# First raw-Bass version of fused layernorm, cross-attention and top-2-of-8 expert FFN, with hand-written semaphores on five engines

A Trainium2 kernel in raw Bass, reviewed for correctness before it was run.

## The reference

~~~python
import numpy as np
import jax
import jax.numpy as jnp
def _softmax(x, axis=-1):
    return jax.nn.softmax(x, axis=axis)
def _gelu(x):
    return jax.nn.gelu(x, approximate=True)
def _silu(x):
    return jax.nn.silu(x)
def _sigmoid(x):
    return jax.nn.sigmoid(x)
def _layernorm(x, axis=-1, eps=1e-05):
    m = jnp.mean(x, axis=axis, keepdims=True)
    v = jnp.var(x, axis=axis, keepdims=True)
    return (x - m) / jnp.sqrt(v + eps)
def _scatter_add(tgt, idx, src, axis=0):
    return tgt.at[idx].add(src)
def _segment_sum(src, seg, n):
    return jax.ops.segment_sum(src, seg, n)
kernel_name = 'mk_xattn_ffn_d1_seqx_r4_8e2e26'
def setup_inputs(seed: int=0):
    np.random.seed(seed)
    _w = jnp.asarray
    def _rec_inputs():
        import jax
        import jax.numpy as jnp
        _rk = jax.random.key(seed)
        x = -0.0003929 + 0.9999 * jax.random.normal(jax.random.fold_in(_rk, 1), (4, 512, 256), jnp.float32)
        _lenS = 512 - jax.random.randint(jax.random.fold_in(_rk, 7), (4,), 0, max(1, 512 // 4) + 1, jnp.int32)
        _lenS2 = 512 - jax.random.randint(jax.random.fold_in(_rk, 8), (4,), 0, max(1, 512 // 4) + 1, jnp.int32)
        _ctx_768P = jax.random.normal(jax.random.fold_in(_rk, 11), (4, 16, 192), jnp.float32)
        _ctx_768c = jax.random.dirichlet(jax.random.fold_in(_rk, 511), 0.3 * jnp.ones((16,), jnp.float32), (4, 512))
        _ctx_768t = jnp.einsum('bsk,bkd->bsd', _ctx_768c, _ctx_768P)
        _ctx_768t = _ctx_768t * jax.lax.rsqrt(jnp.mean(jnp.square(_ctx_768t)) + 1e-12) * 0.953939
        ctx_768 = -7.36909e-05 + 0.999899 * (_ctx_768t + 0.3 * jax.random.normal(jax.random.fold_in(_rk, 611), (4, 512, 192), jnp.float32))
        return (x, ctx_768)
    x, ctx_768 = _rec_inputs()
    def _L0_xattn_setup():
        import jax, jax.numpy as jnp
        import numpy as np
        IMG_DIM, TXT_DIM, HID = (256, 192, 256)
        B, LQ, LK = (8, 512, 512)
        key = jax.random.key(seed)
        ks = jax.random.split(key, 8)
        s_img = 1.0 / np.sqrt(IMG_DIM)
        s_txt = 1.0 / np.sqrt(TXT_DIM)
        return {'image_features': jax.random.normal(ks[0], (B, LQ, IMG_DIM), jnp.float32), 'text_features': jax.random.normal(ks[1], (B, LK, TXT_DIM), jnp.float32), 'Wq': jax.random.uniform(ks[2], (IMG_DIM, HID), jnp.float32, -s_img, s_img), 'bq': jax.random.uniform(ks[3], (HID,), jnp.float32, -s_img, s_img), 'Wk': jax.random.uniform(ks[4], (TXT_DIM, HID), jnp.float32, -s_txt, s_txt), 'bk': jax.random.uniform(ks[5], (HID,), jnp.float32, -s_txt, s_txt), 'Wv': jax.random.uniform(ks[6], (TXT_DIM, HID), jnp.float32, -s_txt, s_txt), 'bv': jax.random.uniform(ks[7], (HID,), jnp.float32, -s_txt, s_txt)}
    _L0_xattn_all = _L0_xattn_setup()
    _L0_xattn_in = {k: v for k, v in _L0_xattn_all.items() if k in ('Wq', 'bq', 'Wk', 'bk', 'Wv', 'bv')}
    del _L0_xattn_all
    def _L0_ffn_setup():
        import jax, jax.numpy as jnp
        import numpy as np
        B, S, H, M, E, K = (4, 512, 256, 1024, 8, 2)
        key = jax.random.key(seed)
        ks = jax.random.split(key, 6)
        x = jax.random.normal(ks[0], (B, S, H), dtype=jnp.float32)
        Wr = jax.random.normal(ks[1], (E, H), dtype=jnp.float32) * (1.0 / np.sqrt(H))
        W1 = jax.random.normal(ks[2], (E, M, H), dtype=jnp.float32) * np.sqrt(2.0 / (H + M))
        b1 = jax.random.normal(ks[3], (E, M), dtype=jnp.float32) * 1e-06
        W2 = jax.random.normal(ks[4], (E, H, M), dtype=jnp.float32) * np.sqrt(2.0 / (H + M))
        b2 = jax.random.normal(ks[5], (E, H), dtype=jnp.float32) * 1e-06
        return {'x': x, 'Wr': Wr, 'W1': W1, 'b1': b1, 'W2': W2, 'b2': b2}
    _L0_ffn_all = _L0_ffn_setup()
    _L0_ffn_in = {k: v for k, v in _L0_ffn_all.items() if k in ('Wr', 'W1', 'b1', 'W2', 'b2')}
    del _L0_ffn_all
    return {'x': x, 'ctx_768': ctx_768, 'L0_xattn_Wq': _L0_xattn_in['Wq'], 'L0_xattn_bq': _L0_xattn_in['bq'], 'L0_xattn_Wk': _L0_xattn_in['Wk'], 'L0_xattn_bk': _L0_xattn_in['bk'], 'L0_xattn_Wv': _L0_xattn_in['Wv'], 'L0_xattn_bv': _L0_xattn_in['bv'], 'L0_ffn_Wr': _L0_ffn_in['Wr'], 'L0_ffn_W1': _L0_ffn_in['W1'], 'L0_ffn_b1': _L0_ffn_in['b1'], 'L0_ffn_W2': _L0_ffn_in['W2'], 'L0_ffn_b2': _L0_ffn_in['b2']}
def reference(x, ctx_768, L0_xattn_Wq, L0_xattn_bq, L0_xattn_Wk, L0_xattn_bk, L0_xattn_Wv, L0_xattn_bv, L0_ffn_Wr, L0_ffn_W1, L0_ffn_b1, L0_ffn_W2, L0_ffn_b2):
    import jax
    import jax.numpy as jnp
    def _L0_xattn_ref(image_features, text_features, Wq, bq, Wk, bk, Wv, bv):
        import jax, jax.numpy as jnp
        import numpy as np
        IMG_DIM, TXT_DIM, HID = (256, 192, 256)
        B, LQ, LK = (8, 512, 512)
        query = jnp.einsum('bqi,ih->bqh', image_features, Wq) + bq
        key = jnp.einsum('bkt,th->bkh', text_features, Wk) + bk
        value = jnp.einsum('bkt,th->bkh', text_features, Wv) + bv
        scale = 1.0 / jnp.sqrt(jnp.asarray(HID, query.dtype))
        scores = jnp.einsum('bqh,bkh->bqk', query, key) * scale
        weights = jax.nn.softmax(scores, axis=-1)
        attended = jnp.einsum('bqk,bkh->bqh', weights, value)
        return attended
    def _L0_ffn_ref(x, Wr, W1, b1, W2, b2):
        import jax, jax.numpy as jnp
        import numpy as np
        B, S, H, M, E, K = (4, 512, 256, 1024, 8, 2)
        logits = jnp.einsum('bsh,eh->bse', x, Wr)
        probs = jax.nn.softmax(logits, axis=-1)
        top_v, top_i = jax.lax.top_k(probs, K)
        top_v = top_v / jnp.sum(top_v, axis=-1, keepdims=True)
        out = jnp.zeros_like(x)
        for e in range(E):
            w_e = jnp.sum(jnp.where(top_i == e, top_v, 0.0), axis=-1)
            h = jnp.einsum('bsh,mh->bsm', x, W1[e]) + b1[e]
            h = jax.nn.gelu(h, approximate=False)
            y = jnp.einsum('bsm,hm->bsh', h, W2[e]) + b2[e]
            out = out + y * w_e[..., None]
        return out
    x = x + _L0_xattn_ref(_layernorm(x, axis=-1), ctx_768, L0_xattn_Wq, L0_xattn_bq, L0_xattn_Wk, L0_xattn_bk, L0_xattn_Wv, L0_xattn_bv)
    x = x + _L0_ffn_ref(_layernorm(x, axis=-1), L0_ffn_Wr, L0_ffn_W1, L0_ffn_b1, L0_ffn_W2, L0_ffn_b2)
    return x
_drawn_inputs = setup_inputs
def setup_inputs(seed=0):
    import zlib
    import numpy as np
    out = dict(_drawn_inputs(seed))
    spreads = {}
    factors = {'L0_xattn_bq': 4.631, 'L0_xattn_bk': 8.0, 'L0_ffn_b1': 8.0, 'L0_ffn_b2': 8.0}
    for name, (base, spread) in spreads.items():
        noise = np.random.default_rng([zlib.crc32(name.encode()), seed]).standard_normal(out[name].shape)
        drawn = base * np.exp(spread * noise) if base else spread * noise
        out[name] = jnp.asarray(drawn.astype(out[name].dtype))
    for name, factor in factors.items():
        out[name] = (out[name] * factor).astype(out[name].dtype)
    return out
~~~

## The kernel

A first version; none has passed the check yet.

The kernel runs the whole block in fp32. Per batch it does layernorm, Q/K/V projections, softmax attention and the residual add, then a second layernorm, router gates and eight dense experts weighted by those gates. Projections alternate between two PSUM banks through one numbered schedule, with ScalarE draining even uses and VectorE odd ones. Scores, transposes and outputs each have their own bank pair, so consecutive query tiles overlap. Inputs and expert weights are double-buffered, GpSimd computes the reciprocal square roots and the x + bv term, and `link` serialises dependent VectorE steps.

~~~python
from contextlib import ExitStack
import concourse.bass as bass
from concourse import mybir
F32 = mybir.dt.float32
ALU = mybir.AluOpType
ACT = mybir.ActivationFunctionType
AX = mybir.AxisListType
P = 128
B, LQ, D = 4, 512, 256
LK, TXT = 512, 192
E, M = 8, 1024
EPS = 1e-5
SCALE = float(D) ** -0.5
QT = LQ // P
KT = LK // P
NT = B * QT
DC = D // P
MC = M // P
TXT2 = TXT - P
def projection_order():
    order = []
    def keys_values(b):
        order.extend([("k", b, 0), ("k", b, 1)] + [("v", b, t) for t in range(KT)])
    def queries(b):
        order.extend([("xt", b, 0), ("xt", b, 1), ("q", b, 0), ("q", b, 1)])
    def route(b):
        order.extend([("x2t", b, 0), ("x2t", b, 1), ("logits", b, 0), ("none", b, 0)])
    for b in range(B):
        keys_values(b)
        if b:
            route(b - 1)
        queries(b)
    route(B - 1)
    return {use: n for n, use in enumerate(order)}
def build(nc, x, ctxT, Wq, bq, Wk, bk, Wv, bv, WrT, W1T, b1, W2T, b2, out):
    uses = projection_order()
    with ExitStack() as ctx:
        def sb(name, shape, dt=F32):
            return ctx.enter_context(nc.sbuf_tensor(name, shape, dt))
        def psum(name, shape, dt=F32):
            return ctx.enter_context(nc.psum_tensor(name, shape, dt))
        def sem(name):
            return ctx.enter_context(nc.semaphore(name))
        ident = sb("ident", [P, P])
        zero = sb("zero", [P, P])
        wq_sb = sb("wq_sb", [P, DC, D])
        wk_sb = sb("wk_sb", [P, 2, D])
        wv_sb = sb("wv_sb", [P, 2, D])
        wr_sb = sb("wr_sb", [P, DC, E])
        bq_sb = sb("bq_sb", [P, DC])
        bqs_sb = sb("bqs_sb", [P, DC])
        bk_sb = sb("bk_sb", [P, DC])
        bv_sb = sb("bv_sb", [P, D])
        half = sb("half", [P, NT])
        rank8 = sb("rank8", [P, QT, E])
        x_sb = sb("x_sb", [P, 2, QT, D])
        ctx_sb = sb("ctx_sb", [P, 2, 2, LK])
        xn = sb("xn", [P, QT, D])
        xnT = sb("xnT", [P, DC, LQ])
        kT = sb("kT", [P, DC, LK])
        qT = sb("qT", [P, DC, LQ])
        v_sb = sb("v_sb", [P, KT, D])
        probs = sb("probs", [P, 2, LK])
        probsT = sb("probsT", [P, 2, KT, P])
        xbv = sb("xbv", [P, QT, D])
        stats = sb("stats", [P, 2, NT, 6])
        mv = sb("mv", [P, 2, NT, 2])
        vare = sb("vare", [P, 2, NT])
        rstd = sb("rstd", [P, 2, NT])
        negmax = sb("negmax", [P, NT])
        rowsum = sb("rowsum", [P, NT])
        rowinv = sb("rowinv", [P, NT])
        acc = sb("acc", [P, NT, D])
        xn2 = sb("xn2", [P, QT, D])
        x2T = sb("x2T", [P, DC, NT * P])
        lg = sb("lg", [P, NT, E])
        ez = sb("ez", [P, NT, E])
        rt = sb("rt", [P, 8, QT, E])
        rc = sb("rc", [P, 12, QT])
        gates = sb("gates", [P, NT, E])
        w1_sb = sb("w1_sb", [P, 2, DC, M])
        w2_sb = sb("w2_sb", [P, 2, MC, D])
        b1_sb = sb("b1_sb", [P, E, MC])
        b2_sb = sb("b2_sb", [P, E, D])
        g_sb = sb("g_sb", [P, MC, LQ])
        yt = sb("yt", [P, 2, D])
        proj = [psum(f"proj{i}", [P, 512]) for i in range(2)]
        s_ps = [psum(f"s_ps{i}", [P, 512]) for i in range(2)]
        t_ps = [psum(f"t_ps{i}", [P, 512]) for i in range(2)]
        o_ps = [psum(f"o_ps{i}", [P, 512]) for i in range(2)]
        w_in = sem("w_in"); b_in = sem("b_in")
        x_in = [sem(f"x_in{i}") for i in range(2)]
        ctx_in = [sem(f"ctx_in{i}") for i in range(2)]
        consts = sem("consts")
        proj_full = sem("proj_full")
        proj_free = [sem("proj_free_act"), sem("proj_free_dve")]
        ln_var = sem("ln_var"); ln_rstd = sem("ln_rstd"); xn_ready = sem("xn_ready")
        ln2_var = sem("ln2_var"); ln2_rstd = sem("ln2_rstd"); xn2_ready = sem("xn2_ready")
        xbv_ready = sem("xbv_ready")
        s_full = sem("s_full"); max_ready = sem("max_ready"); p_ready = sem("p_ready")
        t_full = sem("t_full"); pt_ready = [sem("pt_act"), sem("pt_dve")]
        o_full = sem("o_full"); x2_ready = sem("x2_ready")
        lz_ready = sem("lz_ready"); ez_ready = sem("ez_ready")
        chain = sem("chain"); pchain = sem("pchain")
        w1_in = [sem(f"w1_in{i}") for i in range(2)]
        h_full = sem("h_full"); g_ready = sem("g_ready")
        y_full = sem("y_full"); y_added = sem("y_added")
        stored = sem("stored")
        block = ctx.enter_context(nc.Block())
        @block.sync
        def _(sp):
            for t, a in ((wk_sb, Wk), (wv_sb, Wv)):
                sp.dma_start(t[:, 0, :], a[0:P, :]).then_inc(w_in, 16)
                sp.dma_start(t[0:TXT2, 1, :], a[P:TXT, :]).then_inc(w_in, 16)
            for b in range(B):
                if b >= 2:
                    sp.wait_ge(proj_full, uses["v", b - 2, KT - 1] + 1)
                    sp.wait_ge(xn_ready, b - 1)
                    sp.wait_ge(xbv_ready, b - 1)
                sp.dma_start(ctx_sb[:, b % 2, 0, :], ctxT[b, 0:P, :]).then_inc(ctx_in[b % 2], 16)
                sp.dma_start(ctx_sb[0:TXT2, b % 2, 1, :], ctxT[b, P:TXT, :]).then_inc(ctx_in[b % 2], 16)
                sp.dma_start(x_sb[:, b % 2, :, :], x[b].rearrange("(t p) d -> p t d", p=P)).then_inc(x_in[b % 2], 16)
                if b == 0:
                    sp.dma_start(wq_sb[:], Wq.rearrange("(c p) n -> p c n", p=P)).then_inc(w_in, 16)
                    sp.dma_start(wr_sb[:], WrT.rearrange("(c p) n -> p c n", p=P)).then_inc(w_in, 16)
            for e in range(E):
                if e >= 2:
                    sp.wait_ge(y_full, (e - 1) * NT)
                sp.dma_start(w1_sb[:, e % 2, :, :], W1T[e].rearrange("(c p) m -> p c m", p=P)).then_inc(w1_in[e % 2], 16)
                sp.dma_start(w2_sb[:, e % 2, :, :], W2T[e].rearrange("(c p) d -> p c d", p=P)).then_inc(w1_in[e % 2], 16)
            sp.wait_ge(y_added, E * NT)
            sp.dma_start(out.rearrange("(t p) d -> p t d", p=P), acc[:]).then_inc(stored, 16)
            sp.wait_ge(stored, 16)
        @block.gpsimd
        def _(pool):
            nc.gpsimd.memset(zero[:], 0.0).then_inc(pchain, 1)
            nc.gpsimd.memset(half[:], -0.5).then_inc(consts, 1)
            pool.wait_ge(pchain, 1)
            nc.gpsimd.affine_select(out=ident[:], in_=zero[:], compare_op=ALU.not_equal, fill=1.0, base=0,
                                    pattern=[[-1, P]], channel_multiplier=1).then_inc(consts, 1)
            nc.gpsimd.iota(rank8[:], pattern=[[0, QT], [-1, E]], base=E, channel_multiplier=0,
                           allow_small_or_imprecise_dtypes=True).then_inc(consts, 1)
            pool.dma_start(bq_sb[:], bq).then_inc(b_in, 16)
            pool.dma_start(bk_sb[:], bk).then_inc(b_in, 16)
            pool.dma_start(bv_sb[:], bv.partition_broadcast(P)).then_inc(b_in, 16)
            pool.dma_start(b1_sb[:], b1).then_inc(b_in, 16)
            pool.dma_start(b2_sb[:], b2.partition_broadcast(P)).then_inc(b_in, 16)
            pool.wait_ge(b_in, 80)
            pool.wait_ge(consts, 3)
            def rsqrt(which, b, var, done):
                pool.wait_ge(var, b + 1)
                nc.gpsimd.tensor_tensor(rstd[:, which, b * QT:(b + 1) * QT], vare[:, which, b * QT:(b + 1) * QT],
                                        half[:, b * QT:(b + 1) * QT], ALU.pow).then_inc(done, 1)
            rsqrt(0, 0, ln_var, ln_rstd)
            for b in range(B):
                pool.wait_ge(x_in[b % 2], 16 * (b // 2 + 1))
                if b:
                    pool.wait_ge(x2_ready, QT * b)
                for q in range(QT):
                    i = nc.gpsimd.tensor_tensor(xbv[:, q, :], x_sb[:, b % 2, q, :], bv_sb[:], ALU.add)
                i.then_inc(xbv_ready, 1)
                if b + 1 < B:
                    rsqrt(0, b + 1, ln_var, ln_rstd)
                rsqrt(1, b, ln2_var, ln2_rstd)
        @block.tensor
        def _(pe):
            pe.wait_ge(consts, 3)
            pe.wait_ge(w_in, 96)
            def begin(use):
                n = uses[use]
                if n >= 2:
                    pe.wait_ge(proj_free[n % 2], n // 2)
                return proj[n % 2]
            def keys_values(b):
                pe.wait_ge(ctx_in[b % 2], 32 * (b // 2 + 1))
                rows = [P, TXT2]
                for c in range(DC):
                    bank = begin(("k", b, c))
                    for t in range(2):
                        i = nc.tensor.matmul(bank[:, 0:LK], wk_sb[0:rows[t], t, c * P:(c + 1) * P],
                                             ctx_sb[0:rows[t], b % 2, t, :], start=(t == 0), stop=(t == 1))
                    i.then_inc(proj_full, 1)
                for k in range(KT):
                    bank = begin(("v", b, k))
                    for t in range(2):
                        i = nc.tensor.matmul(bank[:, 0:D], ctx_sb[0:rows[t], b % 2, t, k * P:(k + 1) * P],
                                             wv_sb[0:rows[t], t, :], start=(t == 0), stop=(t == 1))
                    i.then_inc(proj_full, 1)
            def transposed(name, b, src, ready):
                pe.wait_ge(ready, b + 1)
                for c in range(DC):
                    bank = begin((name, b, c))
                    for q in range(QT):
                        i = nc.tensor.transpose(bank[:, q * P:(q + 1) * P], src[:, q, c * P:(c + 1) * P], ident[:])
                    i.then_inc(proj_full, 1)
            def queries(b):
                transposed("xt", b, xn, xn_ready)
                pe.wait_ge(proj_free[0], uses["xt", b, 0] // 2 + 1)
                pe.wait_ge(proj_free[1], uses["xt", b, 1] // 2 + 1)
                for c in range(DC):
                    bank = begin(("q", b, c))
                    for t in range(DC):
                        i = nc.tensor.matmul(bank[:, 0:LQ], wq_sb[:, t, c * P:(c + 1) * P], xnT[:, t, :],
                                             start=(t == 0), stop=(t == DC - 1))
                    i.then_inc(proj_full, 1)
            def scores(b, q):
                n = QT * b + q
                if q == 0:
                    pe.wait_ge(proj_free[0], uses["q", b, 0] // 2 + 1)
                    pe.wait_ge(proj_free[1], uses["q", b, 1] // 2 + 1)
                if n >= 2:
                    pe.wait_ge(p_ready, n - 1)
                for c in range(DC):
                    i = nc.tensor.matmul(s_ps[n % 2][:, 0:LK], qT[:, c, q * P:(q + 1) * P], kT[:, c, :],
                                         start=(c == 0), stop=(c == DC - 1))
                i.then_inc(s_full, 1)
            def turn(b, q):
                n = QT * b + q
                pe.wait_ge(p_ready, n + 1)
                if n >= 2:
                    pe.wait_ge(pt_ready[n % 2], n // 2)
                for k in range(KT):
                    i = nc.tensor.transpose(t_ps[n % 2][:, k * P:(k + 1) * P], probs[:, n % 2, k * P:(k + 1) * P], ident[:])
                i.then_inc(t_full, 1)
            def attend(b, q):
                n = QT * b + q
                pe.wait_ge(pt_ready[n % 2], n // 2 + 1)
                if n >= 2:
                    pe.wait_ge(x2_ready, n - 1)
                for k in range(KT):
                    i = nc.tensor.matmul(o_ps[n % 2][:, 0:D], probsT[:, n % 2, k, :], v_sb[:, k, :],
                                         start=(k == 0), stop=(k == KT - 1))
                i.then_inc(o_full, 1)
            def route(b):
                transposed("x2t", b, xn2, xn2_ready)
                bank = begin(("logits", b, 0))
                pe.wait_ge(proj_free[0], uses["x2t", b, 0] // 2 + 1)
                pe.wait_ge(proj_free[1], uses["x2t", b, 1] // 2 + 1)
                for q in range(QT):
                    for c in range(DC):
                        i = nc.tensor.matmul(bank[:, q * E:(q + 1) * E], x2T[:, c, (QT * b + q) * P:(QT * b + q + 1) * P],
                                             wr_sb[:, c, :], start=(c == 0), stop=(c == DC - 1))
                i.then_inc(proj_full, 2)
            for b in range(B):
                keys_values(b)
                if b:
                    route(b - 1)
                queries(b)
                scores(b, 0)
                scores(b, 1)
                for q in range(QT):
                    turn(b, q)
                    if q + 2 < QT:
                        scores(b, q + 2)
                    attend(b, q)
            route(B - 1)
            for e in range(E):
                pe.wait_ge(w1_in[e % 2], 32 * (e // 2 + 1))
                for b in range(B):
                    for m in range(MC):
                        n = (e * B + b) * MC + m
                        if n >= 2:
                            pe.wait_ge(g_ready, n - 1)
                        else:
                            pe.wait_ge(proj_free[1], uses["x2t", B - 1, 1] // 2 + 2)
                        for c in range(DC):
                            i = nc.tensor.matmul(s_ps[n % 2][:, 0:LQ], w1_sb[:, e % 2, c, m * P:(m + 1) * P],
                                                 x2T[:, c, b * LQ:(b + 1) * LQ], start=(c == 0), stop=(c == DC - 1))
                        i.then_inc(h_full, 1)
                    pe.wait_ge(g_ready, (e * B + b + 1) * MC)
                    for q in range(QT):
                        n = (e * B + b) * QT + q
                        if n >= 2:
                            pe.wait_ge(y_added, n - 1)
                        for m in range(MC):
                            i = nc.tensor.matmul(o_ps[n % 2][:, 0:D], g_sb[:, m, q * P:(q + 1) * P], w2_sb[:, e % 2, m, :],
                                                 start=(m == 0), stop=(m == MC - 1))
                        i.then_inc(y_full, 1)
        @block.scalar
        def _(act):
            act.wait_ge(b_in, 80)
            act.wait_ge(consts, 4)
            def take(use, out_ap, in_ap, bias=None, scale=1.0):
                n = uses[use]
                act.wait_ge(proj_full, n + 1)
                if bias is None:
                    nc.scalar.activation(out_ap, in_ap, ACT.Copy, scale=scale).then_inc(proj_free[0], 1)
                else:
                    nc.scalar.activation(out_ap, in_ap, ACT.Identity, bias=bias, scale=scale).then_inc(proj_free[0], 1)
            def soft(b, q):
                n = QT * b + q
                act.wait_ge(max_ready, n + 1)
                if n >= 2:
                    act.wait_ge(t_full, n - 1)
                nc.scalar.activation(probs[:, n % 2, :], s_ps[n % 2][:, 0:LK], ACT.Exp, bias=negmax[:, n:n + 1],
                                     accum_out=rowsum[:, n:n + 1]).then_inc(p_ready, 1)
            def take_turned(b, q):
                n = QT * b + q
                act.wait_ge(t_full, n + 1)
                if n >= 2:
                    act.wait_ge(o_full, n - 1)
                nc.scalar.activation(probsT[:, 0, :, :].rearrange("p a b -> p (a b)"), t_ps[0][:], ACT.Copy).then_inc(pt_ready[0], 1)
            def route(b):
                take(("x2t", b, 0), x2T[:, 0, b * LQ:(b + 1) * LQ], proj[0][:])
                take(("logits", b, 0), lg[:, b * QT:(b + 1) * QT, :].rearrange("p a b -> p (a b)"), proj[0][:, 0:QT * E])
                act.wait_ge(lz_ready, b + 1)
                nc.scalar.activation(ez[:, b * QT:(b + 1) * QT, :], rt[:, 0, :, :], ACT.Exp).then_inc(ez_ready, 1)
            for b in range(B):
                take(("k", b, 0), kT[:, 0, :], proj[0][:, 0:LK], bias=bk_sb[:, 0:1])
                take(("v", b, 0), v_sb[:, 0, :], proj[0][:, 0:D])
                take(("v", b, 2), v_sb[:, 2, :], proj[0][:, 0:D])
                if b:
                    route(b - 1)
                take(("xt", b, 0), xnT[:, 0, :], proj[0][:])
                take(("q", b, 0), qT[:, 0, :], proj[0][:], bias=bqs_sb[:, 0:1], scale=SCALE)
                soft(b, 0)
                soft(b, 1)
                take_turned(b, 0)
                soft(b, 2)
                soft(b, 3)
                take_turned(b, 2)
            route(B - 1)
            for e in range(E):
                for b in range(B):
                    if e + b:
                        act.wait_ge(y_full, (e * B + b) * QT)
                    for m in range(MC):
                        n = (e * B + b) * MC + m
                        act.wait_ge(h_full, n + 1)
                        nc.scalar.activation(g_sb[:, m, :], s_ps[n % 2][:, 0:LQ], ACT.Gelu,
                                             bias=b1_sb[:, e, m:m + 1]).then_inc(g_ready, 1)
        @block.vector
        def _(dve):
            steps = [0]
            def link(ins):
                steps[0] += 1
                ins.then_inc(chain, 1)
                dve.wait_ge(chain, steps[0])
            dve.wait_ge(b_in, 80)
            nc.vector.tensor_scalar(bqs_sb[:], bq_sb[:], SCALE, None, ALU.mult).then_inc(consts, 1)
            dve.wait_ge(consts, 4)
            def take(use, out_ap, in_ap, *ops):
                n = uses[use]
                dve.wait_ge(proj_full, n + 1)
                if ops:
                    nc.vector.tensor_scalar(out_ap, in_ap, *ops).then_inc(proj_free[1], 1)
                else:
                    nc.vector.tensor_copy(out_ap, in_ap).then_inc(proj_free[1], 1)
            def moments(which, n, src):
                link(nc.vector.bn_stats(stats[:, which, n, :], src))
                link(nc.vector.bn_aggr(mv[:, which, n, :], stats[:, which, n, :]))
            def variance(which, b, done):
                s = slice(QT * b, QT * (b + 1))
                nc.vector.tensor_scalar(vare[:, which, s], mv[:, which, s, 1], EPS, None, ALU.add).then_inc(done, 1)
            def normal(which, b, q, dst, src):
                n = QT * b + q
                return nc.vector.tensor_scalar(dst, src, mv[:, which, n, 0:1], rstd[:, which, n:n + 1],
                                               ALU.subtract, ALU.mult)
            def ln1_moments(b):
                dve.wait_ge(x_in[b % 2], 16 * (b // 2 + 1))
                for q in range(QT):
                    moments(0, QT * b + q, x_sb[:, b % 2, q, :])
                variance(0, b, ln_var)
            def ln1_apply(b):
                dve.wait_ge(ln_rstd, b + 1)
                if b:
                    dve.wait_ge(proj_full, uses["xt", b - 1, 1] + 1)
                for q in range(QT):
                    i = normal(0, b, q, xn[:, q, :], x_sb[:, b % 2, q, :])
                i.then_inc(xn_ready, 1)
            def ln2_apply(b):
                dve.wait_ge(ln2_rstd, b + 1)
                if b:
                    dve.wait_ge(proj_full, uses["x2t", b - 1, 1] + 1)
                for q in range(QT):
                    i = normal(1, b, q, xn2[:, q, :], acc[:, QT * b + q, :])
                i.then_inc(xn2_ready, 1)
            def row_max(b, q):
                n = QT * b + q
                dve.wait_ge(s_full, n + 1)
                nc.vector.tensor_reduce(negmax[:, n:n + 1], s_ps[n % 2][:, 0:LK], AX.X, ALU.max,
                                        negate=True).then_inc(max_ready, 1)
            def take_turned(b, q):
                n = QT * b + q
                dve.wait_ge(t_full, n + 1)
                if n >= 2:
                    dve.wait_ge(o_full, n - 1)
                nc.vector.tensor_copy(probsT[:, 1, :, :].rearrange("p a b -> p (a b)"), t_ps[1][:]).then_inc(pt_ready[1], 1)
            def residual(b, q):
                n = QT * b + q
                dve.wait_ge(p_ready, n + 1)
                link(nc.vector.reciprocal(rowinv[:, n:n + 1], rowsum[:, n:n + 1]))
                dve.wait_ge(o_full, n + 1)
                if q == 0:
                    dve.wait_ge(xbv_ready, b + 1)
                nc.vector.scalar_tensor_tensor(out=acc[:, n, :], in0=o_ps[n % 2][:, 0:D], scalar=rowinv[:, n:n + 1],
                                               in1=xbv[:, q, :], op0=ALU.mult, op1=ALU.add).then_inc(x2_ready, 1)
                dve.wait_ge(x2_ready, n + 1)
                moments(1, n, acc[:, n, :])
            def wide(a):
                return a.unsqueeze(2).to_broadcast([P, QT, E])
            def route(b):
                s = slice(QT * b, QT * (b + 1))
                take(("x2t", b, 1), x2T[:, 1, b * LQ:(b + 1) * LQ], proj[1][:])
                dve.wait_ge(proj_free[0], uses["logits", b, 0] // 2 + 1)
                link(nc.vector.tensor_reduce(rc[:, 0, :], lg[:, s, :], AX.X, ALU.max))
                nc.vector.tensor_tensor(rt[:, 0, :, :], lg[:, s, :], wide(rc[:, 0, :]), ALU.subtract).then_inc(lz_ready, 1)
                dve.wait_ge(ez_ready, b + 1)
                link(nc.vector.tensor_reduce(rc[:, 1, :], ez[:, s, :], AX.X, ALU.add))
                link(nc.vector.reciprocal(rc[:, 2, :], rc[:, 1, :]))
                link(nc.vector.tensor_tensor(rt[:, 1, :, :], ez[:, s, :], wide(rc[:, 2, :]), ALU.mult))
                link(nc.vector.tensor_reduce(rc[:, 3, :], rt[:, 1, :, :], AX.X, ALU.max))
                link(nc.vector.tensor_tensor(rt[:, 2, :, :], rt[:, 1, :, :], wide(rc[:, 3, :]), ALU.is_equal))
                link(nc.vector.tensor_tensor(rt[:, 2, :, :], rt[:, 2, :, :], rank8[:], ALU.mult))
                link(nc.vector.tensor_reduce(rc[:, 4, :], rt[:, 2, :, :], AX.X, ALU.max))
                link(nc.vector.tensor_tensor(rt[:, 3, :, :], rank8[:], wide(rc[:, 4, :]), ALU.is_equal))
                link(nc.vector.scalar_tensor_tensor(out=rt[:, 4, :, :], in0=rt[:, 3, :, :], scalar=-2.0,
                                                    in1=rt[:, 1, :, :], op0=ALU.mult, op1=ALU.add))
                link(nc.vector.tensor_reduce(rc[:, 5, :], rt[:, 4, :, :], AX.X, ALU.max))
                link(nc.vector.tensor_tensor(rt[:, 5, :, :], rt[:, 4, :, :], wide(rc[:, 5, :]), ALU.is_equal))
                link(nc.vector.tensor_tensor(rt[:, 5, :, :], rt[:, 5, :, :], rank8[:], ALU.mult))
                link(nc.vector.tensor_reduce(rc[:, 6, :], rt[:, 5, :, :], AX.X, ALU.max))
                link(nc.vector.tensor_tensor(rt[:, 6, :, :], rank8[:], wide(rc[:, 6, :]), ALU.is_equal))
                link(nc.vector.tensor_tensor(rc[:, 7, :], rc[:, 3, :], rc[:, 5, :], ALU.add))
                link(nc.vector.reciprocal(rc[:, 8, :], rc[:, 7, :]))
                link(nc.vector.tensor_tensor(rc[:, 9, :], rc[:, 3, :], rc[:, 8, :], ALU.mult))
                link(nc.vector.tensor_tensor(rc[:, 10, :], rc[:, 5, :], rc[:, 8, :], ALU.mult))
                link(nc.vector.tensor_tensor(rt[:, 3, :, :], rt[:, 3, :, :], wide(rc[:, 9, :]), ALU.mult))
                link(nc.vector.tensor_tensor(rt[:, 6, :, :], rt[:, 6, :, :], wide(rc[:, 10, :]), ALU.mult))
                link(nc.vector.tensor_tensor(gates[:, s, :], rt[:, 3, :, :], rt[:, 6, :, :], ALU.add))
                dve.wait_ge(proj_full, uses["none", b, 0] + 1)
                nc.vector.tensor_copy(rc[:, 11, :], rc[:, 0, :]).then_inc(proj_free[1], 1)
            ln1_moments(0)
            ln1_apply(0)
            for b in range(B):
                take(("k", b, 1), kT[:, 1, :], proj[1][:, 0:LK], bk_sb[:, 1:2], None, ALU.add)
                take(("v", b, 1), v_sb[:, 1, :], proj[1][:, 0:D])
                if b:
                    ln2_apply(b - 1)
                take(("v", b, 3), v_sb[:, 3, :], proj[1][:, 0:D])
                if b:
                    route(b - 1)
                take(("xt", b, 1), xnT[:, 1, :], proj[1][:])
                take(("q", b, 1), qT[:, 1, :], proj[1][:], bq_sb[:, 1:2], SCALE, ALU.add, ALU.mult)
                row_max(b, 0)
                row_max(b, 1)
                row_max(b, 2)
                residual(b, 0)
                take_turned(b, 1)
                row_max(b, 3)
                residual(b, 1)
                residual(b, 2)
                if b + 1 < B:
                    ln1_moments(b + 1)
                take_turned(b, 3)
                residual(b, 3)
                variance(1, b, ln2_var)
                if b + 1 < B:
                    ln1_apply(b + 1)
            ln2_apply(B - 1)
            route(B - 1)
            for e in range(E):
                for b in range(B):
                    for q in range(QT):
                        n = (e * B + b) * QT + q
                        t = QT * b + q
                        dve.wait_ge(y_full, n + 1)
                        link(nc.vector.tensor_tensor(yt[:, n % 2, :], o_ps[n % 2][:, 0:D], b2_sb[:, e, :], ALU.add))
                        nc.vector.scalar_tensor_tensor(out=acc[:, t, :], in0=yt[:, n % 2, :], scalar=gates[:, t, e:e + 1],
                                                       in1=acc[:, t, :], op0=ALU.mult, op1=ALU.add).then_inc(y_added, 1)
def kernel(x, ctx_768, L0_xattn_Wq, L0_xattn_bq, L0_xattn_Wk, L0_xattn_bk, L0_xattn_Wv, L0_xattn_bv,
           L0_ffn_Wr, L0_ffn_W1, L0_ffn_b1, L0_ffn_W2, L0_ffn_b2):
    import numpy as np
    from concourse import bacc
    from concourse.bass_utils import run_bass_kernel_spmd
    def lay(a, *axes):
        a = np.asarray(a)
        return np.ascontiguousarray(a.transpose(*axes) if axes else a)
    arrays = {
        "x": lay(x),
        "ctxT": lay(ctx_768, 0, 2, 1),
        "Wq": lay(L0_xattn_Wq),
        "bq": lay(np.asarray(L0_xattn_bq).reshape(DC, P), 1, 0),
        "Wk": lay(L0_xattn_Wk),
        "bk": lay(np.asarray(L0_xattn_bk).reshape(DC, P), 1, 0),
        "Wv": lay(L0_xattn_Wv),
        "bv": lay(L0_xattn_bv),
        "WrT": lay(L0_ffn_Wr, 1, 0),
        "W1T": lay(L0_ffn_W1, 0, 2, 1),
        "b1": lay(np.asarray(L0_ffn_b1).reshape(E, MC, P), 2, 0, 1),
        "W2T": lay(L0_ffn_W2, 0, 2, 1),
        "b2": lay(L0_ffn_b2),
    }
    nc = bacc.Bacc("TRN2", target_bir_lowering=False, num_devices=1)
    args = [nc.dram_tensor(n, a.shape, mybir.dt.from_np(a.dtype), kind="ExternalInput").ap() for n, a in arrays.items()]
    out = nc.dram_tensor("out", (NT * P, D), F32, kind="ExternalOutput").ap()
    build(nc, *args, out)
    r = run_bass_kernel_spmd(nc, [arrays], core_ids=[0])
    return r.results[0]["out"].reshape(B, LQ, D)
~~~

## The check

The check is the build for the chip, then a run in the instruction-level simulator with its race detector on. The run must end, and the outputs must be finite and agree with the reference within bounds. The ways it can end:

A. it passes
B. a data race: two accesses to the same memory (SBUF, PSUM or DRAM) that nothing orders, a PSUM bank conflict among them
C. a semaphore race: a wait that different increments can meet, or an increment or clear that is not ordered with a wait and can change what the wait sees
D. deadlock or hang: instructions wait on each other for ever, whether the build finds the cycle, the simulator stops, or the run times out
E. NaN or inf turns up in an output or on the way
F. wrong values: finite, but they differ from the reference by more than the check allows
G. a read of memory that was never written or still holds another tile's data, or an access out of bounds
H. the build refuses the kernel: no space, an operand or instruction that the hardware rules do not allow, or a check of the builder such as low-precision accumulation
I. the chip stops the program with an error

## The review, before the run

**Space.** The eight `[P, 512]` fp32 PSUM tensors fill the eight banks exactly. SBUF comes to about 155 KiB per partition, below the roughly 208 KiB usable.

**Projection banks.** Every group in `projection_order` has even length, so ScalarE always gets even uses and VectorE odd ones.
- Batch 0 uses 0..9, batch 1 starts at 10, and route(0) takes 16..19.
- Before use n its bank has been freed n//2 times, which is what `begin` waits for.
- The "none" slot is covered by `i.then_inc(proj_full, 2)` and freed by the `rc[:, 11, :]` copy.
- An increment of 2 on a matmul is unusual, and the builder might object. The arithmetic is right.

**Attention pipeline.** Reuse of each buffer is ordered.
- `s_ps`: `p_ready >= n-1`; the row max is covered through `max_ready`.
- `probs`: `t_full >= n-1`.
- `t_ps`: `pt_ready[n%2] >= n//2`.
- `probsT`: `o_full >= n-1`.
- `o_ps`: `x2_ready >= n-1`.
- `kT`, `v_sb`, `qT`, `xnT`: the overwriting engine waits on a `proj_full` that PE raises after the old readers.

Tracing one batch over PE, ScalarE and VectorE finds no cycle. The route handshake `lz_ready`/`ez_ready` and Pool's order (xbv, next rstd, second rstd) also close.

**Loads.** `x_sb` and `ctx_sb` slots reload after the last V projection, `xn_ready` and `xbv_ready` of batch b-2. Expert weights reload at `y_full >= (e-1)*NT`, which is 16 for e=2. `w_in` totals 96 and `b_in` 80, and both are waited only at the total, so concurrent DMAs cannot mislead.

**FFN.** `g_sb` is rewritten only after `y_full` reaches (e*B+b)*QT. `s_ps` and `o_ps` wait on `g_ready` and `y_added` at n-1. The first two h tiles wait for the last "none" free, which follows every attention read. The output DMA waits for 128 additions.

**VectorE dependencies.** Read-after-write pairs go through `link`, `x2_ready` or a cross-engine wait. `acc` crosses experts with many links in between.

**Layouts and numerics.** K chunks are 128 and 64, and the unwritten half of `wk_sb` and `ctx_sb` is not read. Bias and scale agree: ScalarE uses scaled `bqs_sb`, VectorE uses (q + bq)·SCALE. Adding bv after normalisation is valid. Top-2 ties go to the lowest index through `rank8`. The logits groups share a bank but run one after another, so clearing written-bits does no harm.

**Least trusted: `consts`.** This is the only semaphore with two producing engines. Pool adds one each for `half`, `ident` and `rank8`; VectorE adds a fourth after `bqs_sb`. ScalarE and VectorE wait for the full 4, but PE has `pe.wait_ge(consts, 3)` and Pool has `pool.wait_ge(consts, 3)`. Three of four is ambiguous.

VectorE's increment follows only `dve.wait_ge(b_in, 80)`. Those DMAs are issued by Pool after the iota in program order, but nothing waits for the iota, the affine_select or the half memset to complete first. The Trainium skill, in "PSUM — Partial Sum Buffer", says a sequencer waits only for earlier instructions to be dispatched, not completed. On paper the 3 can therefore be half + ident + bqs, with iota outstanding.

In real timing the DMAs take far longer, and in-order Pool completion still gives PE its `ident` and Pool its `half`. The values would be right. A detector that asks which increments satisfy a wait has grounds to object. Every other two-engine handshake is split into two semaphores (`proj_free`, `pt_ready`), which makes this one stand out. A separate semaphore for `bqs_sb`, or waiting for 4 on PE and Pool, would close it.

Remaining build risks are `ALU.pow` on GpSimd and positional arguments such as those of `tensor_reduce`.

A 28%, B 6%, C 43%, D 3%, E 2%, F 3%, G 2%, H 12%, I 1%

Forecast: C

## The result

The version failed with a semaphore race.

~~~text
SemaphoreRace: Pool (I-117) waits for semaphore $106 consts >= 3, which can be met by Pool (I-104) (incremented it to 1), Pool (I-106) (incremented it to 2), Pool (I-109) (incremented it to 3) and also by Pool (I-104) (incremented it to 1), Pool (I-106) (incremented it to 2), DVE (I-3281) (incremented it to 4): on hardware the wait may pass after either.
~~~

## The repair

A later version passed the same check. Against the failing version:

~~~diff
--- before.py
+++ after.py
@@ -91,7 +91,7 @@
         w_in = sem("w_in"); b_in = sem("b_in")
         x_in = [sem(f"x_in{i}") for i in range(2)]
         ctx_in = [sem(f"ctx_in{i}") for i in range(2)]
-        consts = sem("consts")
+        consts = sem("consts"); bqs_ready = sem("bqs_ready")
         proj_full = sem("proj_full")
         proj_free = [sem("proj_free_act"), sem("proj_free_dve")]
         ln_var = sem("ln_var"); ln_rstd = sem("ln_rstd"); xn_ready = sem("xn_ready")
@@ -279,7 +279,7 @@
         @block.scalar
         def _(act):
             act.wait_ge(b_in, 80)
-            act.wait_ge(consts, 4)
+            act.wait_ge(bqs_ready, 1)
             def take(use, out_ap, in_ap, bias=None, scale=1.0):
                 n = uses[use]
                 act.wait_ge(proj_full, n + 1)
@@ -337,8 +337,8 @@
                 ins.then_inc(chain, 1)
                 dve.wait_ge(chain, steps[0])
             dve.wait_ge(b_in, 80)
-            nc.vector.tensor_scalar(bqs_sb[:], bq_sb[:], SCALE, None, ALU.mult).then_inc(consts, 1)
-            dve.wait_ge(consts, 4)
+            nc.vector.tensor_scalar(bqs_sb[:], bq_sb[:], SCALE, None, ALU.mult).then_inc(bqs_ready, 1)
+            dve.wait_ge(consts, 3)
             def take(use, out_ap, in_ap, *ops):
                 n = uses[use]
                 dve.wait_ge(proj_full, n + 1)
~~~

## Which parts matter

Each of these was run through the same check:

- only the part of the repair at lines 94 to 94 (from `consts = sem("consts")`) of the failing version: failed with a semaphore race, as before
- the repair without its part at lines 282 to 282 (from `act.wait_ge(consts, 4)`) of the failing version: deadlocked ("DeadlockException: Deadlock detected! / simulate(): machine quiescent with 47 timeline(s) still parked — deadlock: /   core 0 I-125: parked on SemWait { wait: SyncWait { sync_type: semaphore, id: 111, ant_name: Some("ln_var"), wait_mode: sem_ge_imm, wait_value: Some(2), wait_reg: None }, receive_overhead_ns: 35 }")
- the repair without its part at lines 340 to 341 (from `nc.vector.tensor_scalar(bqs_sb[:], bq_sb[:], SCALE, None, ALU.mult).th`) of the failing version: failed with a semaphore race, as before

## Why

**The fault.** `consts` has two producing engines, and two engines wait for three of its four increments. On Pool, the memset of `half`, the `affine_select` into `ident` and the `iota` into `rank8` each add 1. On VectorE, `nc.vector.tensor_scalar(bqs_sb[:], bq_sb[:], SCALE, None, ALU.mult).then_inc(consts, 1)` adds the fourth. Pool then runs `pool.wait_ge(consts, 3)`, and PE opens with `pe.wait_ge(consts, 3)`.

**How the message arises.** Taken in code order, Pool's three increments are I-104 (`half`), I-106 (`ident`) and I-109 (`rank8`). I-3281 is VectorE's `bqs_sb` step, and I-117 is Pool's one wait on `consts`. In the simulated order the VectorE increment came last, "incremented it to 4".

Nothing in the code forces that order. VectorE's step is held only by `dve.wait_ge(b_in, 80)`. The five DMAs that fill `b_in` are issued by Pool after the iota in program order, but no wait makes them follow the iota's completion.

So 1 + 1 + 1 = 3 can be `half`, `ident`, `rank8`, or it can be `half`, `ident`, `bqs_sb`. These are the two sets the tool prints. The earlier `pool.wait_ge(b_in, 80)` does not help, because it is the same event that releases VectorE.

PE's wait has the same ambiguity by the same arithmetic. The message names only Pool's.

**The repair.** The part at 340 to 341 removes the race. VectorE now increments `bqs_ready`, so `consts` has one producer and a total of 3. A wait for 3 is a wait for everything. The second line of that part lowers VectorE's own wait from 4 to 3, because 4 is no longer reachable. It still covers the iota, whose `rank8` VectorE reads in `route`. The repair without this part failed with a semaphore race, as before.

The line at 94 only declares the new semaphore. Alone, it failed as before.

The line at 282 does not act on the race; it keeps the rest running. With 340 to 341 applied and 282 left out, ScalarE waits for `consts` 4 while the total is 3, so it never starts. The deadlock follows:
- PE issues projection uses 0 and 1, then stops in `begin` for use 2, waiting for `proj_free[0]` to reach 1, which only ScalarE can supply.
- VectorE drains use 1, then stops at use 3, waiting for `proj_full` to reach 4.
- VectorE therefore never reaches `variance(0, b, ln_var)` for batch 1.
- Pool, at `rsqrt(0, b + 1, ln_var, ln_rstd)` in its b = 0 trip, waits for `ln_var` 2. That is the parked wait in the printed message.

The new ScalarE wait is sufficient. ScalarE reads `bqs_sb`, but none of `ident`, `half` or `rank8`.

The repair is a cure: after it the wait has only one meaning.

**Not settled.** Raising the Pool and PE waits to 4 should also remove the ambiguity, since 4 is the total, and should not deadlock, since VectorE's increment depends on neither wait; not run. No run shows the race on PE's wait separately.

## On a chip

Probably no wrong values from this race: at `consts` 3 VectorE can have supplied only one increment, so Pool's first two, `half` and `ident`, are done, and the one possibly unfinished result, `rank8`, is read only by VectorE, which waits for 4. This rests on the code and on the Trainium skill, "TensorE: Matmul & The Clock Gate", which states that each GpSimd core works its queue strictly in order; no chip run is shown. The ambiguity is real, though, and a reader of `rank8` placed behind a wait for 3 could take unfinished data.

## The review in hindsight

The review was right, in both letter and place. The deciding step was counting producers per semaphore, which singled out `consts`, and then naming the alternative set: "On paper the 3 can therefore be half + ident + bqs, with iota outstanding." That is the second set in the tool's message. It also named both waiters and saw that `dve.wait_ge(b_in, 80)` gives no order against the iota.

Its first suggested cure, a separate semaphore for `bqs_sb`, is the repair that passed. Its second, waiting for 4 on PE and Pool, is not run.

It left 28% on a pass, and it noted that the values would be right. That concern bears on harm on a chip; it does not change whether the wait is ambiguous. The builder worries it raised, `i.then_inc(proj_full, 2)`, `ALU.pow` on GpSimd and positional arguments such as those of `tensor_reduce`, were unfounded: the repair leaves those lines as they were and passed.

## What to carry to other kernels

For each semaphore, list the engines that increment it and the total, then compare every wait with that total. If two engines increment it and a wait asks for less than the total, look for another set of increments that reaches the value; to the detector, a DMA that follows a compute instruction in program order on the issuing engine does not show that instruction complete, unless a wait for it or an explicit drain stands between them. Giving the second producer its own semaphore removed the ambiguity here, but every wait that counted the moved increment must be changed too, according to what its engine reads, and an engine that reads both producers' results needs a wait on each semaphore unless one wait covers both, as `max_ready` does for ScalarE here because VectorE waited for `s_full` first: one wait left at the old total deadlocked this kernel, and the parked wait printed was on another engine and another semaphore.
